# A change to a kernel

A Trainium2 kernel in raw Bass. Each change is traced through the code before it is run; then its result is given, and at the end why.

## The inputs

From the reference program:

~~~python
kernel_name = 'mk_xattn_ffn_d2_seqx_r4_3a98b7'
~~~

The reference program's inputs, by name, type and shape:

~~~text
x: float32 [4, 512, 512]
ctx_2048: float32 [4, 512, 512]
mask_BxS2_bk0: bool [4, 512]
L0_ffn_gate_w: float32 [1408, 512]
L0_ffn_up_w: float32 [1408, 512]
L0_ffn_down_w: float32 [512, 1408]
L0_ffn_gate_s: float32 [1408]
L0_ffn_up_s: float32 [1408]
L0_ffn_down_s: float32 [512]
L1_ffn_w_gate: float32 [2048, 512]
L1_ffn_w_up: float32 [2048, 512]
L1_ffn_w_down: float32 [512, 2048]
~~~

## The kernel

This version passes the check below. Parts that the changes do not touch are left out, as marked.

~~~python
import concourse.bass as bass
from concourse import mybir
from contextlib import ExitStack
T, D, B, S2 = 2048, 512, 4, 512
I0, I1 = 1408, 2048
P = 128
NT = T // P
TPB = NT // B
KD = D // P
C0, C1 = I0 // P, I1 // P
PAIRS = NT // 2
FP8_MAX, ACT_FLOOR, W_FLOOR = 448.0, 1e-4, 1e-6
Q_EPS, LN_EPS = 1e-5, 1e-5
HALF_OFFSET = 1536.0
ROUND_HALF = 2.0 ** 23 + 0x6600
ROUND_E4M3 = 1.5 * 2.0 ** 20
E4M3_LEAST = 2.0 ** -6
EXPONENT = 0x7F800000
MASKED = -1e30
ISQ_D, ISQ_I1 = float(D) ** -0.5, float(I1) ** -0.5
SM_SCALE = float(D) ** -0.5
def fused_blocks(nc, x, ctx_t, ctx_n, mask, gate_t, up_t, down_t, gate_s, up_s, down_s,
                 wg_t, wu_t, wd_t, had512, had128, eye, half, out):
    fp32, bf16, fp16 = mybir.dt.float32, mybir.dt.bfloat16, mybir.dt.float16
    i32, u8 = mybir.dt.int32, mybir.dt.uint8
    ALU = mybir.AluOpType
    ACT = mybir.ActivationFunctionType
    AX = mybir.AxisListType
    RMAX, RADD = bass.bass_isa.ReduceOp.max, bass.bass_isa.ReduceOp.add
    with ExitStack() as ctx:
        def sb(name, shape, dt=fp32):
            return ctx.enter_context(nc.sbuf_tensor(name, shape, dt))
        def sem(name):
            return ctx.enter_context(nc.semaphore(name))
        X = sb("X", [P, NT, D])
        H512 = sb("H512", [P, KD, D], fp16)
        H128 = sb("H128", [P, P])
        I32 = sb("I32", [P, P])
        I16 = sb("I16", [P, P], fp16)
        mhalf = sb("mhalf", [P, 1])
        bn, mv, carrier, ve, rstd = {}, {}, {}, {}, {}
        for r in ("a", "b"):
            bn[r], mv[r], carrier[r] = sb("bn_" + r, [P, 2, 6]), sb("mv_" + r, [P, 2, 2]), sb("carrier_" + r, [P, 2])
# ... lines 44 to 65 left out
        KB = 256
        arena = sb("arena", [P, 161 * KB])
        def cut(kb, words, dt=fp32):
            a = arena[:, int(kb * KB):int(kb * KB) + words]
            return a if dt == fp32 else a.bitcast(dt)
# ... lines 71 to 102 left out
        c_xT = [cut(4 + 2 * u, 512).rearrange("p (k m) -> p k m", k=KD) for u in range(2)]
        c_p = [cut(8 + 2 * u, 512) for u in range(2)]
        c_pT = [cut(12 + 2 * u, 512).rearrange("p (k m) -> p k m", k=KD) for u in range(2)]
        HA = [cut(82 + 8 * u, 2048) for u in range(2)]
        HB = cut(98, 2048)
        HC = [cut(106 + 8 * u, 2048) for u in range(2)]
        hT = cut(122, 2048).rearrange("p (c m) -> p c m", c=C1)
        Y = cut(130, 2048)
        yr = cut(138, 2048)
        yrh = yr.bitcast(fp16).rearrange("p (c m t) -> p c m t", m=P, t=2)
        HD = cut(0, 2048)
        HL = [cut(34 + 8 * u, 2048) for u in range(2)]
        yqT = cut(150, 1024, bf16).rearrange("p (c m) -> p c m", c=C1)
# ... lines 116 to 126 left out
        ps = ctx.enter_context(nc.psum_tensor("ps", [P, 8, 512], fp32))
        def bank(i):
            return ps[:, i, :]
        def bank4(i):
            return ps[:, i, :].rearrange("p (k m) -> p k m", k=4)
        x_in = [sem(f"x_in{e}") for e in range(B)]
        x0_in = [sem("x_in_tile0"), sem("x_in_tile1")]
        cT0_in = [sem(f"cT_in0_{b}") for b in range(KD)]
        cT_in, const_in, row_in, had_in = [sem(f"cT_in{e}") for e in range(B)], sem("const_in"), sem("row_in"), sem("had_in")
# ... lines 136 to 153 left out
        ctx2_in = sem("ctx2_in")
        c_xn_r, c_tp, c_xT_r, c_sc, c_neg, c_p_r, c_ptp, c_pT_r, c_ro, c_norm, c_add = (
            sem("c_" + n) for n in ("xn_ready", "transposed", "xT_ready", "scores", "neg_max", "probs", "probs_transposed", "pT_ready", "readout", "norm", "added"))
        d_xn_r, d_tp, d_xh_r, d_xl_r, d_f, d_fsm, d_fr, d_qtp, d_qT_r, d_gu, d_sil_r, d_h_r = (
            sem("d_" + n) for n in ("xn_ready", "transposed", "xh_ready", "xl_ready", "fwht", "front_smalls", "front_rounded", "q_transposed", "qT_ready", "gate_up", "silu", "hidden"))
        d_bf0, d_bfp, d_bfl = sem("d_butterfly_first"), sem("d_butterfly_pool"), sem("d_butterfly_last_tile")
        d_htp, d_hT_r, d_y, d_Y_r, d_ysm, d_yr, d_yqtp, d_yqT_r, d_dn, d_add = (
            sem("d_" + n) for n in ("h_transposed", "hT_ready", "y_product", "Y_ready", "y_smalls", "y_rounded", "yq_transposed", "yqT_ready", "down", "added"))
        out_done = sem("out_done")
        x_v = x.rearrange("(t p) d -> p t d", p=P)
        out_v = out.rearrange("(t p) d -> p t d", p=P)
        def tile_of(t, j):
            return t[:, bass.ds(j, 1), :].rearrange("p a d -> p (a d)")
        def wait(eng, s, v):
            if not isinstance(v, int) or v > 0:
                eng.wait_ge(s, v)
        def tiles(eng, body, lead, lag, start=None, stop=None):
            first = lag + 2 + lag % 2
            end = NT - lead - (NT - lead) % 2
            for k in range(-lead if start is None else start, first):
                body(k, k % 2)
            with eng.Fori(first // 2, end // 2) as pair:
                for u in range(2):
                    body(2 * pair + u, u)
            for k in range(end, NT + lag if stop is None else stop):
                body(k, k % 2)
        def blocks(t, e):
            return t[:, e, :, :].rearrange("p k (n m) -> p (k n) m", m=P)
        def spread(t, e):
            return t[:, e, :].unsqueeze(2).to_broadcast([P, 16, P])
        def at(k, n):
            return isinstance(k, int) and k == n
        def turn_bank(j, n):
            return n % 2 + (0 if at(j, NT - 2) or at(j, NT - 1) else 6)
        def yq_bank(j, n):
            return n + (2 if at(j, NT - 3) or at(j, NT - 2) or at(j, NT - 1) else 6)
        def y_bank(j, n):
            return n - 2 if at(j, NT - 1) and n >= 2 else 6 + n % 2
        def down_bank(j):
            return 4 if at(j, NT - 3) or at(j, NT - 1) else 5
        def front_bank(j, i):
            return i if at(j, 0) else 4 + i
        def on(j):
            return not isinstance(j, int) or 0 <= j < NT
        block = ctx.enter_context(nc.Block())
        w1_src = [w.rearrange("(k p) i -> p k i", p=P) for w in (wg_t, wu_t)] + [wd_t.rearrange("(c p) n -> p c n", p=P)]
        def w1_chunk(n):
            if n < 8:
                return w1_src[n // 4][:, n % 4, :]
            return w1_src[2][:, 4 * (n - 8):4 * (n - 8) + 4, :]
        @block.sync
        def _(sp):
            def ctx_load(e):
                if e >= 2:
                    sp.wait_ge(wdq_r, KD * (e - 1))
                sp.dma_start(ctxT[:, e % 2, :, :], ctx_t[e].rearrange("(k p) m -> p k m", p=P)).then_inc(cT_in[e], 16)
            def x_load(e):
                sp.dma_start(X[:, TPB * e:TPB * e + TPB, :], x_v[:, TPB * e:TPB * e + TPB, :]).then_inc(x_in[e], 16)
            sp.dma_start(X[:, 0, :], x_v[:, 0, :]).then_inc(x0_in[0], 16)
            for dst, src in ((mhalf[:, :], half), (I32[:, :], eye)):
                sp.dma_start(dst, src).then_inc(const_in, 16)
            sp.dma_start(X[:, 1, :], x_v[:, 1, :]).then_inc(x0_in[1], 16)
            sp.dma_start(ctxT[:, 0, 3, :], ctx_t[0][3 * P:4 * P, :]).then_inc(cT0_in[3], 16)
            sp.dma_start(X[:, 2:4, :], x_v[:, 2:4, :]).then_inc(x_in[0], 16)
            for dst, src in ((gs[:, :], gate_s), (us[:, :], up_s), (ds_row[:, :], down_s), (cut(156, 512).bitcast(i32)[0:1, :], mask)):
                sp.dma_start(dst, src).then_inc(row_in, 16)
            sp.wait_ge(gu_in, 32)
            ctx_load(1)
            x_load(1)
            for dst, src in ((H128[:, :], had128), (H512[:, :, :], had512.rearrange("(k p) m -> p k m", p=P))):
                sp.dma_start(dst, src).then_inc(had_in, 16)
            x_load(2)
            x_load(3)
            def w1a_load(k):
                if k >= 2:
                    sp.wait_ge(w1a_done, 3 * (k - 1))
                for i in range(2):
                    sp.dma_start(w1a[k % 2][:, i, :], w1_src[i][:, k // 4, D * (k % 4):D * (k % 4) + D]).then_inc(w1a_in[k % 2], 16)
                sp.dma_start(w1a[k % 2][:, 2, :], w1_src[2][:, k, :]).then_inc(w1a_in[k % 2], 16)
            for k in range(NT):
                if k == 2:
# ... lines 235 to 237 left out
                w1a_load(k)
            sp.wait_ge(mask_r, 2)
            sp.wait_ge(ds_ps, 1)
            sp.wait_ge(a_add, NT)
            for e in range(B):
                if e:
                    sp.wait_ge(ctx2_in, 32 * e)
                for t, src in enumerate((ctx_t, ctx_n)):
                    sp.dma_start(ctxs[:, B - 1 - e, t, :, :], src[e].rearrange("(k p) m -> p k m", p=P)).then_inc(ctx2_in, 16)
            sp.wait_ge(w1a_done, 3 * NT)
            sp.wait_ge(b_add, NT)
            for n in range(12):
                if n >= 2:
                    sp.wait_ge(w1_done, n - 1)
                sp.dma_start(w1raw[n % 2], w1_chunk(n)).then_inc(w1_in[n % 2], 16)
            for j in range(NT):
                sp.wait_ge(d_add, j + 1)
                sp.dma_start(out_v[:, j, :], X[:, j, :]).then_inc(out_done, 16)
            sp.wait_ge(out_done, 16 * NT)
        @block.gpsimd
        def _(pool):
            def root(g, j, u):
                r = room[g]
                pool.wait_ge(st_step[g], 4 * j + 4)
                nc.gpsimd.tensor_tensor(rstd[r][:, u, :], ve[r][:, u, :], mhalf[:, :], ALU.pow).then_inc(st_rstd[g], 1)
            def context_add(e, b):
                pool.wait_ge(c_grid, 8 * e + (8 if e else 2 * b + 2))
                nc.gpsimd.tensor_tensor(wdq[:, e % 2, b, :], wdq[:, e % 2, b, :], ctxT[:, e % 2, b, :], ALU.add).then_inc(c_pround, 1)
            def context_subtract(e, b, n):
                pool.wait_ge(c_pround, n)
                nc.gpsimd.tensor_tensor(wdq[:, e % 2, b, :], wdq[:, e % 2, b, :], ctxT[:, e % 2, b, :], ALU.subtract).then_inc(c_pround, 1)
# ... lines 269 to 305 left out
            tiles(pool, lambda k, u: on(k) and root("c", k, u), 0, 0)
            def first_tile_subtract(s):
                if s == 0:
                    pool.wait_ge(d_bf0, 2)
                else:
                    pool.wait_ge(d_bfp, 2 * s)
                src, dst = ((HB, HA[0]), (HA[0], HD), (HD, HC[0]))[s]
                a, b = (t.rearrange("p (a t w) -> p a t w", t=2, w=2 * P << s) for t in (src, dst))
                nc.gpsimd.tensor_tensor(b[:, :, 1, :], a[:, :, 0, :], a[:, :, 1, :], ALU.subtract).then_inc(d_bfp, 1)
            def pool_stages(j, u):
                pool.wait_ge(d_bf0, 2 * j + 2)
                for s, (src, dst) in enumerate(((HB, HA[u]), (HA[u], HD), (HD, HC[u]))):
                    if s:
                        pool.wait_ge(d_bfp, 6 * j + 2 * s)
                    else:
                        wait(pool, d_bfp, 6 * j)
                    if s == 2:
                        wait(pool, d_htp, 4 * j - 4)
                    a, b = (t.rearrange("p (a t w) -> p a t w", t=2, w=2 * P << s) for t in (src, dst))
                    nc.gpsimd.tensor_tensor(b[:, :, 0, :], a[:, :, 0, :], a[:, :, 1, :], ALU.add).then_inc(d_bfp, 1)
                    nc.gpsimd.tensor_tensor(b[:, :, 1, :], a[:, :, 0, :], a[:, :, 1, :], ALU.subtract).then_inc(d_bfp, 1)
            def d_body(k, u):
                if at(k, 1):
                    first_tile_subtract(0)
                if on(k + 2):
                    root("d", k + 2, u)
                if at(k, 1):
                    first_tile_subtract(1)
                    first_tile_subtract(2)
                elif on(k - 1):
                    pool_stages(k - 1, 1 - u)
            tiles(pool, d_body, 2, 1, stop=NT)
        def half_bank(i):
            return ps[:, i, :].bitcast(fp16).rearrange("p (c m) -> p c m", c=8)
        qT_bank = ps[:, 4, 0:256].bitcast(fp16).rearrange("p (k m) -> p k m", k=KD)
        @block.scalar
        def _(act):
            def context_scaled(e, b):
# ... lines 344 to 346 left out
                for n in range(4):
                    last = nc.scalar.activation(wdq[:, e % 2, b, n * P:n * P + P], ctxT[:, e % 2, b, n * P:n * P + P], ACT.Copy,
                                                scale=cinv[:, e, 4 * b + n:4 * b + n + 1])
                last.then_inc(c_scaled, 1)
            def first_context_back(b):
                if b == 1:
                    act.wait_ge(c_pround, 2)
                else:
                    act.wait_ge(c_round, 2 * b + 2 if b == 0 else 2 * b)
                for n in range(4):
                    last = nc.scalar.activation(wdq[:, 0, b, n * P:n * P + P], wdq[:, 0, b, n * P:n * P + P], ACT.Copy,
                                                scale=csd[:, 0, 4 * b + n:4 * b + n + 1])
                last.then_inc(wdq_r, 1)
            def a_scale(j):
                u = j % 2
# ... lines 362 to 373 left out
            def a_evac(j):
                act.wait_ge(a_tp, j + 1)
                wait(act, a_mm, j - 1)
                nc.scalar.activation(a_xT[j % 2], bank4(4), ACT.Copy).then_inc(a_xT_r, 1)
            def weight_sums(k):
                if k >= NT:
# ... lines 380 to 481 left out
            def d_high(j):
                act.wait_ge(d_tp, j + 1)
                wait(act, d_f, j)
                nc.scalar.activation(d_xh, bank4(front_bank(j, 0)), ACT.Copy).then_inc(d_xh_r, 1)
            def d_round(j, w):
                act.wait_ge(d_fsm, 6 * j + 6)
                wait(act, d_qtp, j)
                nc.scalar.activation(d_r, bank(front_bank(j, 1)), ACT.Copy, bias=ROUND_HALF,
                                     scale=f_sm[:, w, 3:4]).then_inc(d_fr, 1)
            def d_turned(j, w):
                act.wait_ge(d_qtp, j + 1)
                wait(act, d_gu, 4 * j - 4)
                nc.scalar.activation(d_qT[w], qT_bank, ACT.Copy, bias=-HALF_OFFSET).then_inc(d_qT_r, 1)
            tiles(act, c_body, 1, 1)
            def d_silu(k, u, n):
                i = 4 * k + n
                act.wait_ge(d_gu, i + 1)
                wait(act, d_h_r, i - 1)
                nc.scalar.activation(d_sil[n % 2], bank(2 * (n % 2)), ACT.Silu, scale=f_sm[:, u, 4:5]).then_inc(d_sil_r, 1)
            def y_round(j, u, i):
                if i == 0:
                    act.wait_ge(d_ysm, 9 * j + 9)
                    wait(act, d_yqtp, 2 * j)
                nc.scalar.activation(yr[:, 1024 * i:1024 * i + 1024], Y[:, 1024 * i:1024 * i + 1024], ACT.Copy,
                                     bias=ROUND_HALF, scale=y_sm[:, u, 7:8]).then_inc(d_yr, 1)
            def h_evac(j, n):
                act.wait_ge(d_htp, 4 * j + n + 1)
                if n == 0:
                    wait(act, d_y, 4 * j)
                nc.scalar.activation(hT[:, 4 * n:4 * n + 4, :], bank4(turn_bank(j, n)), ACT.Copy).then_inc(d_hT_r, 1)
            def y_evac(j, n):
                act.wait_ge(d_y, 4 * j + n + 1)
                if n == 0:
                    wait(act, d_yr, 2 * j)
                nc.scalar.activation(Y[:, D * n:D * n + D], bank(6 + n % 2), ACT.Copy).then_inc(d_Y_r, 1)
            def yq_evac(j, n):
                act.wait_ge(d_yqtp, 2 * j + n + 1)
                if n == 0:
                    wait(act, d_dn, j)
                nc.scalar.activation(yqT[:, 8 * n:8 * n + 8, :], half_bank(yq_bank(j, n)), ACT.Copy,
                                     bias=-HALF_OFFSET).then_inc(d_yqT_r, 1)
# ... lines 523 to 525 left out
                    act.wait_ge(d_yqtp, 2 * NT - 2)
                nc.scalar.activation(yr[:, D * n:D * n + D], bank(y_bank(NT - 1, n)), ACT.Copy,
                                     bias=ROUND_HALF, scale=y_sm[:, 1, 7:8]).then_inc(d_yr, 1)
            def d_body(k, u):
                w = 1 - u
                front, mid, back, out_part = on(k + 1), on(k), on(k - 2), on(k - 3)
                if front:
                    d_high(k + 1)
                if out_part:
                    y_round(k - 3, w, 0)
                if mid:
                    d_silu(k, u, 0)
                if out_part:
                    y_round(k - 3, w, 1)
                if back:
                    h_evac(k - 2, 0)
                    h_evac(k - 2, 1)
                if mid:
                    d_silu(k, u, 1)
                if back:
                    h_evac(k - 2, 2)
                    h_evac(k - 2, 3)
                if out_part:
                    yq_evac(k - 3, 0)
                    yq_evac(k - 3, 1)
                if at(k, 0):
                    d_silu(0, 0, 2)
                if front:
                    d_round(k + 1, w)
                if at(k, 0):
                    d_silu(0, 0, 3)
                elif mid:
                    d_silu(k, u, 2)
                if back:
                    for n in range(4):
                        y_evac(k - 2, n)
                if front:
                    d_turned(k + 1, w)
                if mid and not at(k, 0):
                    d_silu(k, u, 3)
            def d_drain():
                y_round(12, 0, 0)
                d_silu(15, 1, 0)
                y_round(12, 0, 1)
                d_silu(15, 1, 1)
                for n in range(4):
                    h_evac(13, n)
                d_silu(15, 1, 2)
                yq_evac(12, 0)
                yq_evac(12, 1)
                d_silu(15, 1, 3)
                for n in range(4):
                    y_evac(13, n)
                y_round(13, 1, 0)
                y_round(13, 1, 1)
                h_evac(14, 0)
                h_evac(14, 1)
                yq_evac(13, 0)
                h_evac(14, 2)
                h_evac(14, 3)
                yq_evac(13, 1)
                for n in range(4):
                    y_evac(14, n)
                for n in range(4):
                    h_evac(15, n)
                y_round(14, 0, 0)
                y_round(14, 0, 1)
                yq_evac(14, 0)
                yq_evac(14, 1)
                for n in range(4):
                    last_round(n)
                yq_evac(15, 0)
                yq_evac(15, 1)
# ... lines 599 to 601 left out
        def _(dve):
            V = nc.vector
            def stats(g, j, u):
                s, r = st_step[g], room[g]
                wait(dve, s, 4 * j - 4)
                wait(dve, st_rstd[g], j - 1)
                V.bn_stats(bn[r][:, u, :], tile_of(X, j)).then_inc(s, 1)
                dve.wait_ge(s, 4 * j + 1)
                V.memset(carrier[r][:, u:u + 1], 0.0).then_inc(s, 1)
                V.bn_aggr(mv[r][:, u, :], bn[r][:, u, :]).then_inc(s, 1)
                dve.wait_ge(s, 4 * j + 3)
                V.tensor_scalar(ve[r][:, u, :], mv[r][:, u, 1:2], LN_EPS, None, ALU.add).then_inc(s, 1)
            def norm(g, j, u, dst, ready):
                r = room[g]
                dve.wait_ge(st_rstd[g], j + 1)
                V.tensor_scalar(dst, tile_of(X, j), mv[r][:, u, 0:1], rstd[r][:, u, :], ALU.subtract, ALU.mult).then_inc(ready, 1)
            def first_context_max(b):
                dve.wait_ge(cT0_in[b], 16)
                V.tensor_reduce(cmx[:, 0, 4 * b:4 * b + 4], ctxT[:, 0, b, :].rearrange("p (n m) -> p n m", m=P), AX.X, ALU.max,
                                apply_absolute_value=True).then_inc(c_amax0, 1)
            def context_max(e):
                dve.wait_ge(cT_in[e], 16)
                V.tensor_reduce(cmx[:, e, :], blocks(ctxT, e % 2), AX.X, ALU.max, apply_absolute_value=True).then_inc(c_amax, 1)
# ... lines 625 to 678 left out
            def a_residual(j):
                dve.wait_ge(a_mm, j + 1)
                V.tensor_tensor(tile_of(X, j), tile_of(X, j), bank(5), ALU.add).then_inc(a_add, 1)
            def b_stats(j):
                dve.wait_ge(a_add, j + 1)
                stats("b", j, j % 2)
            def b_norm(j):
                wait(dve, b_tp, j - 3)
                norm("b", j, j % 2, b_xn[j % 4], b_xn_r)
# ... lines 688 to 854 left out
            def front_scales(j, u):
                n = 6 * j
                c = [f_sm[:, u, i:i + 1] for i in range(6)]
                dve.wait_ge(d_f, j + 1)
                wait(dve, d_h_r, 4 * j - 4)
                wait(dve, d_fr, j - 1)
                V.tensor_reduce(c[0], bank(front_bank(j, 1)), AX.X, ALU.max, apply_absolute_value=True).then_inc(d_fsm, 1)
                dve.wait_ge(d_fsm, n + 1)
                V.tensor_scalar(c[1], c[0], ISQ_D, Q_EPS, ALU.mult, ALU.max).then_inc(d_fsm, 1)
                dve.wait_ge(d_fsm, n + 2)
                V.reciprocal(c[2], c[1]).then_inc(d_fsm, 1)
                V.tensor_scalar(c[4], c[1], 1.0 / 127.0, wscale[:, 0:1], ALU.mult, ALU.mult).then_inc(d_fsm, 1)
                V.tensor_scalar(c[5], c[1], 1.0 / 127.0, wscale[:, 1:2], ALU.mult, ALU.mult).then_inc(d_fsm, 1)
                dve.wait_ge(d_fsm, n + 3)
                V.tensor_scalar(c[3], c[2], 127.0 * ISQ_D, None, ALU.mult).then_inc(d_fsm, 1)
            def d_low(j):
                dve.wait_ge(d_xh_r, j + 1)
                V.tensor_tensor(d_xl, bank4(front_bank(j, 0)), d_xh, ALU.subtract).then_inc(d_xl_r, 1)
# ... lines 873 to 881 left out
            def d_hidden(k, u, n):
                i = 4 * k + n
                dve.wait_ge(d_sil_r, i + 1)
                if n == 0:
                    wait(dve, d_bfp, 6 * k - 8)
                V.scalar_tensor_tensor(HA[u][:, D * n:D * n + D], bank(2 * (n % 2) + 1), f_sm[:, u, 5:6], d_sil[n % 2],
                                       ALU.mult, ALU.mult).then_inc(d_h_r, 1)
            def first_stage(j, u):
                dve.wait_ge(d_h_r, 4 * j + 4)
                wait(dve, d_bfp, 6 * j - 4)
                a, b = (t.rearrange("p (a t w) -> p a t w", t=2, w=P) for t in (HA[u], HB))
                V.tensor_tensor(b[:, :, 0, :], a[:, :, 0, :], a[:, :, 1, :], ALU.add).then_inc(d_bf0, 1)
                V.tensor_tensor(b[:, :, 1, :], a[:, :, 0, :], a[:, :, 1, :], ALU.subtract).then_inc(d_bf0, 1)
            def last_butterfly(s):
                if s == 0:
                    dve.wait_ge(d_h_r, 4 * NT)
                else:
                    dve.wait_ge(d_bfl, 2 * s)
                if s == 3:
                    dve.wait_ge(d_htp, 4 * NT - 8)
                src, dst = ((HA[1], HL[0]), (HL[0], HL[1]), (HL[1], HL[0]), (HL[0], HC[1]))[s]
                a, b = (t.rearrange("p (a t w) -> p a t w", t=2, w=P << s) for t in (src, dst))
                V.tensor_tensor(b[:, :, 0, :], a[:, :, 0, :], a[:, :, 1, :], ALU.add).then_inc(d_bfl, 1)
                V.tensor_tensor(b[:, :, 1, :], a[:, :, 0, :], a[:, :, 1, :], ALU.subtract).then_inc(d_bfl, 1)
            def back_max(j, u, i):
                if i == 0:
                    wait(dve, d_add, j - (3 if at(j, 15) or at(j, 14) or at(j, 13) else 1))
                if at(j, NT - 1):
                    dve.wait_ge(d_y, 4 * j + i + 1)
                    y = bank(y_bank(j, i))
                else:
                    dve.wait_ge(d_Y_r, 4 * j + i + 1)
                    y = Y[:, D * i:D * i + D]
                V.tensor_reduce(y_sm[:, u, i:i + 1], y, AX.X, ALU.max, apply_absolute_value=True).then_inc(d_ysm, 1)
            def back_scales(j, u):
                n = 9 * j
                c = [y_sm[:, u, i:i + 1] for i in range(9)]
                dve.wait_ge(d_ysm, n + 4)
                V.tensor_reduce(c[4], y_sm[:, u, 0:4], AX.X, ALU.max).then_inc(d_ysm, 1)
                dve.wait_ge(d_ysm, n + 5)
                V.tensor_scalar(c[5], c[4], ISQ_I1, Q_EPS, ALU.mult, ALU.max).then_inc(d_ysm, 1)
                dve.wait_ge(d_ysm, n + 6)
                V.reciprocal(c[6], c[5]).then_inc(d_ysm, 1)
                V.tensor_scalar(c[8], c[5], 1.0 / 127.0, wscale[:, 2:3], ALU.mult, ALU.mult).then_inc(d_ysm, 1)
                dve.wait_ge(d_ysm, n + 8)
                V.tensor_scalar(c[7], c[6], 127.0 * ISQ_I1, None, ALU.mult).then_inc(d_ysm, 1)
            def first_tile_add(s):
                if s == 0:
                    dve.wait_ge(d_bf0, 2)
                else:
                    dve.wait_ge(d_bfp, 2 * s)
                src, dst = ((HB, HA[0]), (HA[0], HD), (HD, HC[0]))[s]
                a, b = (t.rearrange("p (a t w) -> p a t w", t=2, w=2 * P << s) for t in (src, dst))
                V.tensor_tensor(b[:, :, 0, :], a[:, :, 0, :], a[:, :, 1, :], ALU.add).then_inc(d_bfp, 1)
            def d_residual(j, u):
                dve.wait_ge(d_dn, j + 1)
                V.scalar_tensor_tensor(tile_of(X, j), bank(down_bank(j)), y_sm[:, u, 8:9], tile_of(X, j),
                                       ALU.mult, ALU.add).then_inc(d_add, 1)
            def d_body(k, u):
                w = 1 - u
                front, mid, bfly, back, out_part = on(k + 1), on(k), on(k - 1), on(k - 2), on(k - 3)
                if at(k, 1):
                    first_stage(0, 0)
                    first_tile_add(0)
                if on(k + 2):
                    stats("d", k + 2, u)
                if front:
                    d_low(k + 1)
                if mid:
                    d_hidden(k, u, 0)
                if on(k + 2):
                    wait(dve, d_tp, k + 1)
                    norm("d", k + 2, u, d_xn[u], d_xn_r)
                if at(k, 1):
                    first_tile_add(1)
                elif bfly:
                    first_stage(k - 1, w)
                if mid:
                    d_hidden(k, u, 1)
                if at(k, 0):
                    d_hidden(k, u, 2)
                if front:
                    front_scales(k + 1, w)
                if at(k, 1):
                    first_tile_add(2)
                if mid:
                    d_hidden(k, u, 3 if at(k, 0) else 2)
                if back:
                    back_max(k - 2, u, 0)
                    back_max(k - 2, u, 1)
                if out_part:
                    d_residual(k - 3, w)
                if back:
                    back_max(k - 2, u, 2)
                    back_max(k - 2, u, 3)
                    back_scales(k - 2, u)
                if mid and not at(k, 0):
                    d_hidden(k, u, 3)
            def d_drain():
                first_stage(14, 0)
                for n in range(4):
                    d_hidden(15, 1, n)
                for n in range(4):
                    back_max(13, 1, n)
                back_scales(13, 1)
                last_butterfly(0)
                last_butterfly(1)
                d_residual(12, 0)
                last_butterfly(2)
                last_butterfly(3)
                back_max(14, 0, 0)
                back_max(14, 0, 1)
                d_residual(13, 1)
                back_max(14, 0, 2)
                back_max(14, 0, 3)
                back_scales(14, 0)
                for n in range(4):
                    back_max(15, 1, n)
                back_scales(15, 1)
                d_residual(14, 0)
                d_residual(15, 1)
            tiles(dve, d_body, 2, 3, 0, NT - 1)
            d_drain()
        @block.tensor
        def _(pe):
            M = nc.tensor.matmul
            def transposes(dst, src, eye_sb, done):
                for b in range(KD):
                    last = nc.tensor.transpose(dst[:, b, :], src[:, b * P:b * P + P], eye_sb)
                last.then_inc(done, 1)
            def a_turn(j):
                pe.wait_ge(a_xdq_r, 4 * j + 4)
                wait(pe, a_xT_r, j)
                transposes(bank4(4), a_xdq[j % 2], I32[:, :], a_tp)
            def a_product(j):
# ... lines 1017 to 1019 left out
                for b in range(KD):
                    if e == 0 or j % 4 == 0:
                        pe.wait_ge(wdq_r, KD * e + b + 1)
                    last = M(bank(5), a_xT[u][:, b, :], wdq[:, e % 2, b, :], start=(b == 0), stop=(b == KD - 1))
                last.then_inc(a_mm, 1)
            def max_turn(e):
                if e == 0:
# ... lines 1027 to 1030 left out
            def max_spread(e):
                pe.wait_ge(c_top, 2 * e + 2)
                M(ps[:, 2, 256:272], ones[:, :], cmx_diag[:, e, :], start=True, stop=True).then_inc(c_all, 1)
            def b_turn(j):
                pe.wait_ge(b_xn_r, j + 1)
# ... lines 1036 to 1091 left out
            def c_body(k, u):
# ... lines 1093 to 1101 left out
                if on(k):
# ... lines 1103 to 1107 left out
                    for b in range(KD):
                        last = M(bank(2 + u), c_xT[u][:, b, :],
                                 ctxs[:, bass.ds(B - 1 - e, 1), 0, b, :].rearrange("p a m -> p (a m)"), start=False, stop=(b == KD - 1))
                    last.then_inc(c_sc, 1)
                if at(k, NT - 2):
                    d_turn(0, 0)
# ... lines 1114 to 1119 left out
                if on(k - 1):
# ... lines 1121 to 1123 left out
                    for b in range(KD):
                        last = M(bank(6 + w), c_pT[w][:, b, :],
                                 ctxs[:, bass.ds(B - 1 - e, 1), 1, b, :].rearrange("p a m -> p (a m)"), start=(b == 0), stop=(b == KD - 1))
                    last.then_inc(c_ro, 1)
            def d_turn(j, u):
                pe.wait_ge(d_xn_r, j + 1)
                wait(pe, d_qT_r, j)
                transposes(bank4(front_bank(j, 0)), d_xn[u], I32[:, :], d_tp)
            def d_front(j):
                pe.wait_ge(d_xl_r, j + 1)
                wait(pe, d_add, j - 4)
                if at(j, 0):
                    pe.wait_ge(had_in, 32)
                for b in range(KD):
                    for part in (d_xh, d_xl):
                        last = M(bank(front_bank(j, 1)), part[:, b, :], H512[:, b, :],
                                 start=(b == 0 and part is d_xh), stop=(b == KD - 1 and part is d_xl))
                last.then_inc(d_f, 1)
            def q_turn(j):
                pe.wait_ge(d_fr, j + 1)
                for b in range(KD):
                    last = nc.tensor.transpose(qT_bank[:, b, :], drh[:, b, :, 0], I16[:, :])
                last.then_inc(d_qtp, 1)
            def gate_up(k, u, n):
                if n == 0:
                    pe.wait_ge(d_qT_r, k + 1)
                wait(pe, d_h_r, 4 * k + n - 1)
                for i, W in enumerate((Wg, Wu)):
                    for b in range(KD):
                        last = M(bank(2 * (n % 2) + i), d_qT[u][:, b, :], W[:, b, D * n:D * n + D],
                                 start=(b == 0), stop=(b == KD - 1))
                last.then_inc(d_gu, 1)
            pe.wait_ge(const_in, 32)
            pe.wait_ge(eye16, 1)
# ... lines 1158 to 1160 left out
            pe.wait_ge(row_in, 64)
            M(bank(7), one_f, ds_row[:, :], start=True, stop=True).then_inc(ds_ps, 1)
            a_turn(0)
            a_turn(1)
# ... lines 1165 to 1174 left out
            def h_turn(j, u, n):
                if at(j, 0) and n == 0:
                    pe.wait_ge(c_add, NT)
                if at(j, NT - 1):
                    pe.wait_ge(d_bfl, 7 + n // 2)
                elif n == 0:
                    pe.wait_ge(d_bfp, 6 * j + (6 if at(j, 0) else 5))
                elif n == 2:
                    pe.wait_ge(d_bfp, 6 * j + 6)
                if at(j, NT - 2):
                    pe.wait_ge(d_h_r, 4 * NT - 1)
                elif at(j, NT - 1):
                    pe.wait_ge(d_hT_r, 4 * j)
                elif n == 0:
                    wait(pe, d_Y_r, 4 * j)
                if n >= 2:
                    pe.wait_ge(d_hT_r, 4 * j + n - 1)
                transposes(bank4(turn_bank(j, n)), HC[u][:, D * n:D * n + D], I32[:, :], d_htp)
            def h_last_bits(j, n):
                if n == 0:
                    pe.wait_ge(d_hT_r, 4 * j + 4)
                    if at(j, NT - 2) or at(j, NT - 1):
                        pe.wait_ge(d_Y_r, 4 * j)
                    else:
                        wait(pe, d_yqT_r, 2 * j)
                if n >= 2 and not at(j, NT - 1):
                    pe.wait_ge(d_Y_r, 4 * j + n - 1)
                for b in range(4):
                    last = M(bank(y_bank(j, n))[:, b * P:b * P + P], hT[:, 4 * n + b, :], H128[:, :], start=True, stop=True)
                last.then_inc(d_y, 1)
            def yq_turn(j):
                if at(j, NT - 3):
                    pe.wait_ge(d_h_r, 4 * NT)
                elif at(j, NT - 2) or at(j, NT - 1):
                    pe.wait_ge(d_yqT_r, 2 * j)
                for n in range(2):
                    pe.wait_ge(d_yr, 2 * j + n + 1 if not at(j, NT - 1) else 2 * j + 2 * n + 2)
                    for b in range(8):
                        last = nc.tensor.transpose(half_bank(yq_bank(j, n))[:, b, :], yrh[:, 8 * n + b, :, 0], I16[:, :])
                    last.then_inc(d_yqtp, 1)
            def down(j):
                if at(j, NT - 2) or at(j, NT - 1):
                    pe.wait_ge(d_add, j - 1)
                for c in range(C1):
                    if c % 8 == 0:
                        pe.wait_ge(d_yqT_r, 2 * j + c // 8 + 1)
                    last = M(bank(down_bank(j)), yqT[:, c, :], Wd[:, c, :], start=(c == 0), stop=(c == C1 - 1))
                last.then_inc(d_dn, 1)
            def d_body(k, u):
                w = 1 - u
                front, mid, back, out_part = on(k + 1), on(k), on(k - 2), on(k - 3)
                j = k - 3
                if front:
                    d_turn(k + 1, w)
                if mid and not at(k, 0):
                    gate_up(k, u, 0)
                if back:
                    h_turn(k - 2, u, 0)
                    h_turn(k - 2, u, 1)
                if mid:
                    gate_up(k, u, 1)
                if back:
                    h_turn(k - 2, u, 2)
                    h_turn(k - 2, u, 3)
                if at(k, 0):
                    gate_up(k, u, 2)
                if front:
                    d_front(k + 1)
                if out_part:
                    pe.wait_ge(d_hT_r, 4 * j + 8)
                    wait(pe, d_Y_r, 4 * j + 4)
                    yq_turn(j)
                if mid:
                    gate_up(k, u, 3 if at(k, 0) else 2)
                if back:
                    h_last_bits(k - 2, 0)
                    h_last_bits(k - 2, 1)
                if out_part:
                    pe.wait_ge(d_fr, k + 2)
                    down(j)
                if back:
                    h_last_bits(k - 2, 2)
                    h_last_bits(k - 2, 3)
                if front:
                    q_turn(k + 1)
                if mid and not at(k, 0):
                    gate_up(k, u, 3)
            def d_drain():
                gate_up(15, 1, 0)
                gate_up(15, 1, 1)
                for n in range(4):
                    h_turn(13, 1, n)
                gate_up(15, 1, 2)
                pe.wait_ge(d_hT_r, 56)
                yq_turn(12)
                gate_up(15, 1, 3)
                for n in range(4):
                    h_last_bits(13, n)
                pe.wait_ge(d_add, 12)
                down(12)
                h_turn(14, 0, 0)
                h_turn(14, 0, 1)
                yq_turn(13)
                h_turn(14, 0, 2)
                h_turn(14, 0, 3)
                h_last_bits(14, 0)
                h_last_bits(14, 1)
                down(13)
                h_last_bits(14, 2)
                h_last_bits(14, 3)
                for n in range(4):
                    h_turn(15, 1, n)
                for n in range(4):
                    h_last_bits(15, n)
                yq_turn(14)
                down(14)
                yq_turn(15)
                down(15)
            tiles(pe, d_body, 1, 3, 0, NT - 1)
            d_drain()
def kernel(x, ctx_2048, mask_BxS2_bk0, L0_ffn_gate_w, L0_ffn_up_w, L0_ffn_down_w, L0_ffn_gate_s, L0_ffn_up_s,
# ... lines 1296 to 1302 left out
    arrays = {
# ... lines 1304 to 1311 left out
        "up_s": np.ascontiguousarray(np.asarray(L0_ffn_up_s).reshape(C0, P).T),
        "down_s": np.ascontiguousarray(L0_ffn_down_s).reshape(1, D),
        "wg_t": np.ascontiguousarray(np.asarray(L1_ffn_w_gate).T),
        "wu_t": np.ascontiguousarray(np.asarray(L1_ffn_w_up).T),
        "wd_t": np.ascontiguousarray(np.asarray(L1_ffn_w_down).T),
        "had512": h.astype(np.float16),
        "had128": np.ascontiguousarray(h[:P, :P]),
        "eye": np.eye(P, dtype=np.float32),
        "half": np.full((P, 1), -0.5, np.float32),
    }
    nc = bacc.Bacc("TRN2", target_bir_lowering=False, num_devices=1)
    args = [nc.dram_tensor(f"in_{n}", a.shape, mybir.dt.from_np(a.dtype), kind="ExternalInput").ap() for n, a in arrays.items()]
    out = nc.dram_tensor("out_x", (T, D), mybir.dt.float32, kind="ExternalOutput").ap()
# ... lines 1325 to 1328 left out
~~~

## The check

Each version is built for the chip and then run in the instruction-level simulator with its race detector on. The run must end, and the outputs must be finite and agree with the reference within bounds. A version can fail by a data race, a semaphore race, a deadlock, NaN or inf, wrong values, a read of memory that it has not written, or a refusal by the build. The simulator fills memory that was never written with NaN and refuses most reads of bytes that still belong to an earlier tile.

## Change 1, to the kernel above

~~~diff
--- before.py
+++ after.py
@@ -20,7 +20,7 @@
 ISQ_D, ISQ_I1 = float(D) ** -0.5, float(I1) ** -0.5
 SM_SCALE = float(D) ** -0.5
 def fused_blocks(nc, x, ctx_t, ctx_n, mask, gate_t, up_t, down_t, gate_s, up_s, down_s,
-                 wg_t, wu_t, wd_t, had512, had128, eye, half, out):
+                 wg_t, wu_t, wd_t, had512, eye, half, out):
     fp32, bf16, fp16 = mybir.dt.float32, mybir.dt.bfloat16, mybir.dt.float16
     i32, u8 = mybir.dt.int32, mybir.dt.uint8
     ALU = mybir.AluOpType
@@ -34,7 +34,6 @@
             return ctx.enter_context(nc.semaphore(name))
         X = sb("X", [P, NT, D])
         H512 = sb("H512", [P, KD, D], fp16)
-        H128 = sb("H128", [P, P])
         I32 = sb("I32", [P, P])
         I16 = sb("I16", [P, P], fp16)
         mhalf = sb("mhalf", [P, 1])
@@ -106,7 +105,8 @@
         HA = [cut(82 + 8 * u, 2048) for u in range(2)]
         HB = cut(98, 2048)
         HC = [cut(106 + 8 * u, 2048) for u in range(2)]
-        hT = cut(122, 2048).rearrange("p (c m) -> p c m", c=C1)
+        hTh = cut(122, 1024, fp16).rearrange("p (c m) -> p c m", c=C1)
+        hTl = cut(126, 1024, fp16).rearrange("p (c m) -> p c m", c=C1)
         Y = cut(130, 2048)
         yr = cut(138, 2048)
         yrh = yr.bitcast(fp16).rearrange("p (c m t) -> p c m t", m=P, t=2)
@@ -157,6 +157,7 @@
         d_xn_r, d_tp, d_xh_r, d_xl_r, d_f, d_fsm, d_fr, d_qtp, d_qT_r, d_gu, d_sil_r, d_h_r = (
             sem("d_" + n) for n in ("xn_ready", "transposed", "xh_ready", "xl_ready", "fwht", "front_smalls", "front_rounded", "q_transposed", "qT_ready", "gate_up", "silu", "hidden"))
         d_bf0, d_bfp, d_bfl = sem("d_butterfly_first"), sem("d_butterfly_pool"), sem("d_butterfly_last_tile")
+        d_hl_r = sem("d_hT_low")
         d_htp, d_hT_r, d_y, d_Y_r, d_ysm, d_yr, d_yqtp, d_yqT_r, d_dn, d_add = (
             sem("d_" + n) for n in ("h_transposed", "hT_ready", "y_product", "Y_ready", "y_smalls", "y_rounded", "yq_transposed", "yqT_ready", "down", "added"))
         out_done = sem("out_done")
@@ -220,8 +221,7 @@
             sp.wait_ge(gu_in, 32)
             ctx_load(1)
             x_load(1)
-            for dst, src in ((H128[:, :], had128), (H512[:, :, :], had512.rearrange("(k p) m -> p k m", p=P))):
-                sp.dma_start(dst, src).then_inc(had_in, 16)
+            sp.dma_start(H512[:, :, :], had512.rearrange("(k p) m -> p k m", p=P)).then_inc(had_in, 16)
             x_load(2)
             x_load(3)
             def w1a_load(k):
@@ -326,14 +326,12 @@
                     nc.gpsimd.tensor_tensor(b[:, :, 1, :], a[:, :, 0, :], a[:, :, 1, :], ALU.subtract).then_inc(d_bfp, 1)
             def d_body(k, u):
                 if at(k, 1):
-                    first_tile_subtract(0)
+                    for s in range(3):
+                        first_tile_subtract(s)
+                elif on(k - 1):
+                    pool_stages(k - 1, 1 - u)
                 if on(k + 2):
                     root("d", k + 2, u)
-                if at(k, 1):
-                    first_tile_subtract(1)
-                    first_tile_subtract(2)
-                elif on(k - 1):
-                    pool_stages(k - 1, 1 - u)
             tiles(pool, d_body, 2, 1, stop=NT)
         def half_bank(i):
             return ps[:, i, :].bitcast(fp16).rearrange("p (c m) -> p c m", c=8)
@@ -508,7 +506,7 @@
                 act.wait_ge(d_htp, 4 * j + n + 1)
                 if n == 0:
                     wait(act, d_y, 4 * j)
-                nc.scalar.activation(hT[:, 4 * n:4 * n + 4, :], bank4(turn_bank(j, n)), ACT.Copy).then_inc(d_hT_r, 1)
+                nc.scalar.activation(hTh[:, 4 * n:4 * n + 4, :], bank4(turn_bank(j, n)), ACT.Copy).then_inc(d_hT_r, 1)
             def y_evac(j, n):
                 act.wait_ge(d_y, 4 * j + n + 1)
                 if n == 0:
@@ -529,48 +527,50 @@
             def d_body(k, u):
                 w = 1 - u
                 front, mid, back, out_part = on(k + 1), on(k), on(k - 2), on(k - 3)
+                if out_part:
+                    y_evac(k - 3, 2)
+                    y_evac(k - 3, 3)
+                if mid:
+                    d_silu(k, u, 0)
                 if front:
                     d_high(k + 1)
-                if out_part:
-                    y_round(k - 3, w, 0)
-                if mid:
-                    d_silu(k, u, 0)
-                if out_part:
-                    y_round(k - 3, w, 1)
                 if back:
                     h_evac(k - 2, 0)
                     h_evac(k - 2, 1)
                 if mid:
                     d_silu(k, u, 1)
+                if out_part:
+                    y_round(k - 3, w, 0)
+                    y_round(k - 3, w, 1)
                 if back:
                     h_evac(k - 2, 2)
                     h_evac(k - 2, 3)
+                if front:
+                    d_round(k + 1, w)
+                if mid:
+                    d_silu(k, u, 2)
                 if out_part:
                     yq_evac(k - 3, 0)
                     yq_evac(k - 3, 1)
-                if at(k, 0):
-                    d_silu(0, 0, 2)
-                if front:
-                    d_round(k + 1, w)
-                if at(k, 0):
-                    d_silu(0, 0, 3)
-                elif mid:
-                    d_silu(k, u, 2)
-                if back:
-                    for n in range(4):
-                        y_evac(k - 2, n)
+                if mid:
+                    d_silu(k, u, 3)
                 if front:
                     d_turned(k + 1, w)
-                if mid and not at(k, 0):
-                    d_silu(k, u, 3)
+                if back:
+                    y_evac(k - 2, 0)
+                    y_evac(k - 2, 1)
             def d_drain():
+                y_evac(12, 2)
+                y_evac(12, 3)
+                d_silu(15, 1, 0)
+                d_silu(15, 1, 1)
+                h_evac(13, 0)
+                h_evac(13, 1)
                 y_round(12, 0, 0)
-                d_silu(15, 1, 0)
                 y_round(12, 0, 1)
-                d_silu(15, 1, 1)
-                for n in range(4):
-                    h_evac(13, n)
                 d_silu(15, 1, 2)
+                h_evac(13, 2)
+                h_evac(13, 3)
                 yq_evac(12, 0)
                 yq_evac(12, 1)
                 d_silu(15, 1, 3)
@@ -937,64 +937,88 @@
                 dve.wait_ge(d_dn, j + 1)
                 V.scalar_tensor_tensor(tile_of(X, j), bank(down_bank(j)), y_sm[:, u, 8:9], tile_of(X, j),
                                        ALU.mult, ALU.add).then_inc(d_add, 1)
+            def h_rest(j, n):
+                dve.wait_ge(d_hT_r, 4 * j + n + 1)
+                if n == 0:
+                    wait(dve, d_y, 4 * j)
+                V.tensor_tensor(hTl[:, 4 * n:4 * n + 4, :], bank4(turn_bank(j, n)), hTh[:, 4 * n:4 * n + 4, :],
+                                ALU.subtract).then_inc(d_hl_r, 1)
             def d_body(k, u):
                 w = 1 - u
-                front, mid, bfly, back, out_part = on(k + 1), on(k), on(k - 1), on(k - 2), on(k - 3)
+                front, mid, back, out_part = on(k + 1), on(k), on(k - 2), on(k - 3)
+                if out_part:
+                    back_max(k - 3, w, 2)
+                    back_max(k - 3, w, 3)
+                    back_scales(k - 3, w)
+                if mid:
+                    d_hidden(k, u, 0)
+                if front:
+                    d_low(k + 1)
                 if at(k, 1):
-                    first_stage(0, 0)
-                    first_tile_add(0)
+                    first_tile_add(1)
+                if back:
+                    h_rest(k - 2, 0)
+                    h_rest(k - 2, 1)
+                if mid:
+                    d_hidden(k, u, 1)
+                if at(k, 1):
+                    first_tile_add(2)
+                if front:
+                    front_scales(k + 1, w)
+                if back:
+                    h_rest(k - 2, 2)
+                    h_rest(k - 2, 3)
+                if mid:
+                    d_hidden(k, u, 2)
                 if on(k + 2):
                     stats("d", k + 2, u)
-                if front:
-                    d_low(k + 1)
                 if mid:
-                    d_hidden(k, u, 0)
+                    d_hidden(k, u, 3)
+                    first_stage(k, u)
+                if at(k, 0):
+                    first_tile_add(0)
                 if on(k + 2):
                     wait(dve, d_tp, k + 1)
                     norm("d", k + 2, u, d_xn[u], d_xn_r)
-                if at(k, 1):
-                    first_tile_add(1)
-                elif bfly:
-                    first_stage(k - 1, w)
-                if mid:
-                    d_hidden(k, u, 1)
-                if at(k, 0):
-                    d_hidden(k, u, 2)
-                if front:
-                    front_scales(k + 1, w)
-                if at(k, 1):
-                    first_tile_add(2)
-                if mid:
-                    d_hidden(k, u, 3 if at(k, 0) else 2)
                 if back:
                     back_max(k - 2, u, 0)
                     back_max(k - 2, u, 1)
                 if out_part:
                     d_residual(k - 3, w)
-                if back:
-                    back_max(k - 2, u, 2)
-                    back_max(k - 2, u, 3)
-                    back_scales(k - 2, u)
-                if mid and not at(k, 0):
-                    d_hidden(k, u, 3)
             def d_drain():
-                first_stage(14, 0)
-                for n in range(4):
-                    d_hidden(15, 1, n)
+                back_max(12, 0, 2)
+                back_max(12, 0, 3)
+                back_scales(12, 0)
+                d_hidden(15, 1, 0)
+                d_hidden(15, 1, 1)
+                h_rest(13, 0)
+                h_rest(13, 1)
+                d_hidden(15, 1, 2)
+                h_rest(13, 2)
+                h_rest(13, 3)
+                d_hidden(15, 1, 3)
                 for n in range(4):
                     back_max(13, 1, n)
                 back_scales(13, 1)
                 last_butterfly(0)
                 last_butterfly(1)
                 d_residual(12, 0)
+                h_rest(14, 0)
+                h_rest(14, 1)
                 last_butterfly(2)
+                h_rest(14, 2)
+                h_rest(14, 3)
                 last_butterfly(3)
                 back_max(14, 0, 0)
                 back_max(14, 0, 1)
                 d_residual(13, 1)
                 back_max(14, 0, 2)
                 back_max(14, 0, 3)
+                h_rest(15, 0)
+                h_rest(15, 1)
                 back_scales(14, 0)
+                h_rest(15, 2)
+                h_rest(15, 3)
                 for n in range(4):
                     back_max(15, 1, n)
                 back_scales(15, 1)
@@ -1133,7 +1157,7 @@
                 pe.wait_ge(d_xl_r, j + 1)
                 wait(pe, d_add, j - 4)
                 if at(j, 0):
-                    pe.wait_ge(had_in, 32)
+                    pe.wait_ge(had_in, 16)
                 for b in range(KD):
                     for part in (d_xh, d_xl):
                         last = M(bank(front_bank(j, 1)), part[:, b, :], H512[:, b, :],
@@ -1184,15 +1208,15 @@
                 if at(j, NT - 2):
                     pe.wait_ge(d_h_r, 4 * NT - 1)
                 elif at(j, NT - 1):
-                    pe.wait_ge(d_hT_r, 4 * j)
+                    pe.wait_ge(d_hl_r, 4 * j)
                 elif n == 0:
                     wait(pe, d_Y_r, 4 * j)
                 if n >= 2:
-                    pe.wait_ge(d_hT_r, 4 * j + n - 1)
+                    pe.wait_ge(d_hl_r, 4 * j + n - 1)
                 transposes(bank4(turn_bank(j, n)), HC[u][:, D * n:D * n + D], I32[:, :], d_htp)
             def h_last_bits(j, n):
+                pe.wait_ge(d_hl_r, 4 * j + n + 1)
                 if n == 0:
-                    pe.wait_ge(d_hT_r, 4 * j + 4)
                     if at(j, NT - 2) or at(j, NT - 1):
                         pe.wait_ge(d_Y_r, 4 * j)
                     else:
@@ -1200,7 +1224,9 @@
                 if n >= 2 and not at(j, NT - 1):
                     pe.wait_ge(d_Y_r, 4 * j + n - 1)
                 for b in range(4):
-                    last = M(bank(y_bank(j, n))[:, b * P:b * P + P], hT[:, 4 * n + b, :], H128[:, :], start=True, stop=True)
+                    for part in (hTh, hTl):
+                        last = M(bank(y_bank(j, n))[:, b * P:b * P + P], part[:, 4 * n + b, :], H512[:, 0, 0:P],
+                                 start=(part is hTh), stop=(part is hTl))
                 last.then_inc(d_y, 1)
             def yq_turn(j):
                 if at(j, NT - 3):
@@ -1224,48 +1250,46 @@
                 w = 1 - u
                 front, mid, back, out_part = on(k + 1), on(k), on(k - 2), on(k - 3)
                 j = k - 3
+                if mid and not at(k, 0):
+                    gate_up(k, u, 0)
                 if front:
                     d_turn(k + 1, w)
-                if mid and not at(k, 0):
-                    gate_up(k, u, 0)
                 if back:
                     h_turn(k - 2, u, 0)
                     h_turn(k - 2, u, 1)
                 if mid:
                     gate_up(k, u, 1)
+                if front:
+                    d_front(k + 1)
                 if back:
                     h_turn(k - 2, u, 2)
                     h_turn(k - 2, u, 3)
-                if at(k, 0):
+                if mid:
                     gate_up(k, u, 2)
-                if front:
-                    d_front(k + 1)
                 if out_part:
-                    pe.wait_ge(d_hT_r, 4 * j + 8)
-                    wait(pe, d_Y_r, 4 * j + 4)
+                    pe.wait_ge(d_hl_r, 4 * j + 8)
                     yq_turn(j)
                 if mid:
-                    gate_up(k, u, 3 if at(k, 0) else 2)
+                    gate_up(k, u, 3)
+                if front:
+                    q_turn(k + 1)
                 if back:
                     h_last_bits(k - 2, 0)
                     h_last_bits(k - 2, 1)
                 if out_part:
-                    pe.wait_ge(d_fr, k + 2)
                     down(j)
                 if back:
                     h_last_bits(k - 2, 2)
                     h_last_bits(k - 2, 3)
-                if front:
-                    q_turn(k + 1)
-                if mid and not at(k, 0):
-                    gate_up(k, u, 3)
             def d_drain():
                 gate_up(15, 1, 0)
                 gate_up(15, 1, 1)
-                for n in range(4):
-                    h_turn(13, 1, n)
+                h_turn(13, 1, 0)
+                h_turn(13, 1, 1)
                 gate_up(15, 1, 2)
-                pe.wait_ge(d_hT_r, 56)
+                h_turn(13, 1, 2)
+                h_turn(13, 1, 3)
+                pe.wait_ge(d_hl_r, 56)
                 yq_turn(12)
                 gate_up(15, 1, 3)
                 for n in range(4):
@@ -1315,7 +1339,6 @@
         "wu_t": np.ascontiguousarray(np.asarray(L1_ffn_w_up).T),
         "wd_t": np.ascontiguousarray(np.asarray(L1_ffn_w_down).T),
         "had512": h.astype(np.float16),
-        "had128": np.ascontiguousarray(h[:P, :P]),
         "eye": np.eye(P, dtype=np.float32),
         "half": np.full((P, 1), -0.5, np.float32),
     }
~~~

### Trace

1. The hunks in order:
 - The `had128` argument and the buffer `H128` go.
 - `hT` (fp32, arena 122..130) becomes `hTh` (122..126) and `hTl` (126..130), both fp16.
 - A semaphore `d_hl_r` is added.
 - SP loads only `H512`, so `had_in` ends at 16.
 - Pool runs all butterflies before `root(k+2)`.
 - ACT `h_evac` writes `hTh`, and the ACT body and drain are reordered, with `y_evac` 2 and 3 moved to the next body.
 - DVE gets `h_rest`, `first_stage(k)` moves into body k, and body and drain are reordered.
 - PE changes the `had_in` wait to 16, `d_hT_r` waits to `d_hl_r`, and `h_last_bits` to two fp16 products. It drops the waits on `d_fr` and `d_Y_r`, and is reordered.
 - The `had128` array goes.

2. Operands. `cut(122, 1024, fp16)` is 1024 words, or 2048 fp16 elements, viewed as 16 x 128. The two halves fill the old 8 KiB exactly. `H512[:, 0, 0:P]` holds rows 0..127 and columns 0..127 of `h`, the same slice as `had128`. Both matmul operands are fp16. `h_rest` has one PSUM input (fp32), one SBUF input and an SBUF output, which is within the Trainium skill's PSUM page limit of one PSUM tensor input on VectorE. Argument and array disappear together.

3. Accumulation in `h_last_bits`: for each b, `hTh` has start and `hTl` has stop, back to back on the same 128 columns. Does the start of b=1 spoil b=0? By the PSUM page it clears written-bits for the bank, not data, and b=0 is already complete. The high part plus the remainder carries about 22 bits. Hidden values after four butterfly stages would have to pass 65504 to overflow fp16; nothing printed suggests such size.

4. `had_in`: one DMA adds 16 and PE waits for 16. The only printed wait agrees.

5. `hTh` and `hTl` ownership. `h_evac(j,0)` and `h_rest(j,0)` both wait `d_y` 4j, so every product of tile j-1 is finished. `h_rest(j,n)` waits `d_hT_r` 4j+n+1. `h_last_bits(j,n)` waits `d_hl_r` 4j+n+1, which implies the ACT write too. ACT and DVE read one bank in sequence, never together.

6. Banks 6 and 7 in body k, with k=8 and tile 6. `h_turn(6,0)` waits `d_Y_r` 24, which includes `y_evac(5,3)` at the top of ACT body 8. `h_turn(6,2)` waits `d_hl_r` 25, so bank 6 has been read twice. `yq_turn(5)` waits `d_hl_r` 28; the dropped wait `d_Y_r` 24 was already taken by `h_turn(6,0)`. `h_last_bits(6,0)` waits `d_yqT_r` 12, covering both evacuations of tile 5. `h_last_bits(6,2)` waits `d_Y_r` 25, and `y_evac(6,0)` ends ACT body 8. No overlap remains.

7. Bank 5: `pe.wait_ge(d_fr, k + 2)` before `down` is removed. Can `down(5)` overwrite the front product of tile 9 while it is read? `q_turn(9)` now precedes it and waits `d_fr` 10, the same value. Body k never exceeds 14, so `front` always holds. `d_fr` follows `front_scales`, so the DVE read is covered as well. `d_front(9)` waits `d_add` 5, after residual 4.

8. First trips on Pool and DVE. Pool reaches `root(2)` in body 0 without a butterfly in front. DVE body 0 does hidden 0..3, `first_stage(0)` (`d_bf0`=2), `first_tile_add(0)`, then `norm(2)`. Pool body 1 does subtract 0, so `d_bfp`=2. Subtract 1 follows, and DVE add 1 comes after `d_hidden(1,0)` and `d_low(2)`, giving 4; subtract 2 and add 2 give 6; then `root(3)`, whose stats come later in DVE body 1. Neither add waits on that root, so no cycle. Each threshold 2, 4, 6 needs both engines' increments. `d_hidden(1)` uses `HA[1]`, so `add(0)` into `HA[0]` is free.
 HB and HA[0] are written earlier than before. `first_stage(0)` needs hidden 3, hence `gate_up(0,3)`, which PE issues after all c-phase products. Omitted arena cuts cannot be examined fully, but their PE reads precede that point.

9. Middle trip, Pool and DVE. `first_stage(8)` waits `d_bfp` 44 = 6*7+2, when tile 7 has finished reading HB; Pool body 8 runs stages of tile 7 before `root(10)`. Stage 2 of tile 7 waits `d_htp` 24, given by `h_turn(5,3)` in PE body 7. `h_turn(6,0)` needs `d_bfp` 41, from Pool body 7. `d_hidden(8,0)` waits 40, the end of tile 6 reading `HA[0]`.

10. Deadlock in body 8. PE: gate 0, turn 9, h_turn 0 and 1, gate 1, front 9, h_turn 2 and 3, gate 2, yq_turn 5, gate 3, q_turn 9, last bits, down 5. ACT: `y_evac(5,2..3)`, silu 0, high 9, `h_evac` 0 and 1, silu 1, `y_round(5)`, `h_evac` 2 and 3, round 9, silu 2, `yq_evac`, silu 3, turned, `y_evac(6,0..1)`. DVE: max and scales of 5, hidden 0, low 9, h_rest 0 and 1, hidden 1, `front_scales`, h_rest 2 and 3, hidden 2, stats, hidden 3, and so on. `d_front(9)` needs low 9, which needs high 9 and turn 9, all earlier. `front_scales` needs `d_f` 10, issued before h_turn 2. `d_round` needs the scales. `yq_turn(5)` needs h_rest 3 and `y_round(5)`, both independent of gate 3. `y_round(5)` needs DVE's first lines. Everything advances.

11. `y_sm` counts: DVE order is tile 5 maxima 2, 3 and five scales, then tile 6 maxima 0, 1. The `d_ysm` values 9j+4 and 9j+9 stay contiguous. `back_max(6,0)` waits `d_add` 5, satisfied by body 7. `y_evac(6,0)` waits `d_yr` 12, so Y of tile 5 has been consumed.

12. Drain. Body 14 already runs `first_stage(14)`; Pool body 15 runs its stages. `h_turn(13,2)` waits `d_hl_r` 53, and DVE does h_rest(13,0) after hidden 1 only. `yq_turn(12)` waits 56; `h_last_bits(13,0)` waits `d_yqT_r` 26. For tile 14 `h_turn` uses banks 0 and 1 after `d_h_r` 63. `h_rest(14,0)` follows `d_residual(12)`, whose `down(12)` PE issues before `h_turn(14,0)`.
 `last_butterfly(3)` waits `d_htp` 56, long met. `h_turn(15,0)` waits `d_hl_r` 60; `h_turn(15,2)` waits 61. DVE reaches h_rest(15,0) after `back_max(14,3)`, and ACT runs `h_evac(15,*)` right after `y_evac(14,*)`, so both arrive. `h_rest(15,2)` follows `back_scales(14)`, which waits only on its own maxima.

13. Tile 15 bank reuse: `y_bank(15,2)` is bank 0, last read by `h_rest(15,2)`. Does the weaker per-n wait suffice? `d_hl_r` 63 is exactly that read, and n=3 on bank 1 waits 64. n=0 on bank 6 waits `d_Y_r` 60. Closed.

14. Left-out lines: `last_round`, `c_body` and the arena cuts are partly unseen, so nothing is concluded from them. The riskiest new access is `h_last_bits` reading `hTl` and overwriting a just-read bank; `pe.wait_ge(d_hl_r, 4 * j + n + 1)` closes it. The lost `d_fr` wait is closed by `q_turn` standing first. No fault was found, so the forecast is a pass, with small doubt over rounding and unseen lines.

Verdict before the run: it passes the check (chance of passing: 88 in 100).

### Result

The version failed with a data race.

~~~text
PsumBankConflict: PSUM bank conflict (core 0): PE WRITE(ps) and the earlier DVE READ(ps) both use PSUM bank 6, partitions 0-31, and nothing orders them: the earlier instruction is DVE instruction #846 and engine PE is only synchronized with DVE instructions through #845.
Prior Instruction I-3903 : DVE TensorTensor wait:S[d_hT_ready]>=3 out=[dt.float16@arena_set+65536:[[82432, 128], [1, 512]]] in=[dt.float32@ps_set+3072:[[4096, 128], [1, 512]], dt.float16@arena_set+63488:[[82432, 128], [1, 512]]] op=AluOpType.subtract  update:S[d_hT_low]++1
Current Instruction I-7477 :  PE Matmult wait:S[d_hT_low]>=1 out=[dt.float32@ps_set+3072:[[4096, 128], [1, 128]]] in=[dt.float16@H512_set:[[2048, 128], [1, 128]], dt.float16@arena_set+62464:[[82432, 128], [1, 128]]] start_tensor_calc=True stop_tensor_calc=False tile_size=(128, 128) tile_position=(0, 0) 
~~~

## Trying a fix

The DVE read is `h_rest(0, 2)`: it waits `d_hT_ready` 3, its `hTh` operand at 63488 is 62464 + 1024, and PSUM offset 3072 is bank 6. The PE write is `h_last_bits(0, 0)`, which waits `d_hT_low` 1, given by `h_rest(0, 0)`. `turn_bank(0, 2)` and `y_bank(0, 0)` are both 6. The old wait `d_hT_r` 4j+4 covered all four turned chunks; `pe.wait_ge(d_hl_r, 4 * j + n + 1)` covers only the operand. Later looped tiles and tile 13 inherit the full count from the wait before `yq_turn`, but body 2 has no `out_part`. Product 1 has the same slip on bank 7 against `h_rest(0, 3)`. Product 0 must wait for the third remainder and product 1 for the fourth. One wait for 4j+4 at n == 0 serves both and also covers products 2 and 3.

~~~diff
--- before.py
+++ after.py
@@ -1216,6 +1216,6 @@
                 transposes(bank4(turn_bank(j, n)), HC[u][:, D * n:D * n + D], I32[:, :], d_htp)
             def h_last_bits(j, n):
-                pe.wait_ge(d_hl_r, 4 * j + n + 1)
                 if n == 0:
+                    pe.wait_ge(d_hl_r, 4 * j + 4)
                     if at(j, NT - 2) or at(j, NT - 1):
                         pe.wait_ge(d_Y_r, 4 * j)
~~~

Count 4j+4 comes after all four `h_rest` reads, and each followed its ACT read, so banks 6 and 7 are free and both operand halves are written. All four `h_turn` calls precede the wait. In the drain, `h_rest(14, 3)` needs only `down(12)`, and `h_rest(15, 3)` needs products of tile 14; PE issues both earlier, so no cycle appears. The remaining risk is a second race in the reordered bodies, an unseen line, or fp16 rounding. Chance of passing: 85 in 100.

The patched version passed the check.

The run confirms the cure; the patched version was not run on a chip. No run tests the single wait's need on bank 7; there the argument rests on the code. It adds more order than needed: up to tile 13 product 0 needs only 4j+3, and products 0 and 1 of tiles 14 and 15 lose overlap with remainders on banks 0 and 1. "needs only `down(12)`" is false: `h_rest(14, 3)` also needs `h_turn(14, 3)` and, through `yq_evac(13, 0)`, `yq_turn(13)`, both issued earlier.

## Why change 1 failed

The rule comes from the Trainium skill's PSUM page: a TensorE write and a VectorE read of one bank and quadrant at once raise `PSUM_COLLISION`. A chip would be harmed if they overlap in time; if the write lands first, the remainder is computed from overwritten data. Before the change, DVE did not read the turned chunks in PSUM, and the wait at n == 0 followed all of ACT's reads of them.

The trace in hindsight. Step 6 went wrong. It ran only k=8 and concluded "No overlap remains". It never asked what stands in for the wait before `yq_turn` at k=2, where `out_part = on(k - 3)` is false. Running tile 0 would have shown `h_turn(0, 3)` waiting `d_hl_r` 2 and nothing on PE asking for more until product 2, after products 0 and 1 have written banks 6 and 7.

The `d_fr` 4 wait of `q_turn(3)` does not help on DVE: `front_scales` precedes `h_rest(0, 2)`, which likely explains "through #845". It does cover ACT's `h_evac(0, 2)`.

Step 5 checked the operands of the per-n wait, not the bank it overwrites. Step 8 ran first trips without PE's last-bits. Step 13 put the right question, but only to tile 15. Step 14's claim that the per-n wait closes the overwrite of a just-read bank is false for tile 0.

To carry over. When one wait for a whole tile becomes a wait per chunk, check it against every reader of the bank to be overwritten as well as the operand. Do so in the first body too, where a conditional stage that carries the covering wait is absent.
